# A change to a kernel

A Trainium2 kernel in raw Bass. Each change is traced through the code before it is run; then its result is given, and at the end why.

## The inputs

From the reference program:

~~~python
kernel_name = 'mk_xattn_seq_d4_seqx_r8_0d7540'
~~~

The reference program's inputs, by name, type and shape:

~~~text
x: float32 [8, 128, 128]
ctx_1024: float32 [8, 128, 128]
mask_BxS2_ff1: float32 [8, 128]
L0_xattn_wq: float32 [128, 128]
L0_xattn_wk: float32 [128, 128]
L0_xattn_wv: float32 [128, 128]
L0_xattn_wo: float32 [128, 128]
L0_xattn_bo: float32 [128]
L0_xattn_ln_gamma: float32 [128]
L0_xattn_ln_beta: float32 [128]
L1_xattn_wq: float32 [128, 1024]
L1_xattn_wk: float32 [128, 1024]
L1_xattn_wv: float32 [128, 1024]
L1_xattn_wo: float32 [1024, 128]
L1_xattn_norm_w: float32 [128]
L2_xattn_qkv_w: float32 [384, 128]
L2_xattn_sa_out_w: float32 [128, 128]
L2_xattn_sa_out_b: float32 [128]
L2_xattn_r_w1: float32 [128, 128]
L2_xattn_r_b1: float32 [128]
L2_xattn_r_w2: float32 [1, 128]
L2_xattn_r_b2: float32 [1]
L2_xattn_ca_in_w: float32 [384, 128]
L2_xattn_ca_in_b: float32 [384]
L2_xattn_ca_out_w: float32 [128, 128]
L2_xattn_ca_out_b: float32 [128]
L2_xattn_ff_w1: float32 [512, 128]
L2_xattn_ff_b1: float32 [512]
L2_xattn_ff_w2: float32 [128, 512]
L2_xattn_ff_b2: float32 [128]
L2_xattn_n1_g: float32 [128]
L2_xattn_n1_b: float32 [128]
L2_xattn_n2_g: float32 [128]
L2_xattn_n2_b: float32 [128]
L2_xattn_n3_g: float32 [128]
L2_xattn_n3_b: float32 [128]
L3_xattn_Wq: float32 [16, 128, 8]
L3_xattn_bq: float32 [16, 8]
L3_xattn_Wk: float32 [16, 128, 8]
L3_xattn_bk: float32 [16, 8]
L3_xattn_Wv: float32 [16, 128, 8]
L3_xattn_bv: float32 [16, 8]
L3_xattn_Wo: float32 [128, 128]
L3_xattn_bo: float32 [128]
L3_xattn_gamma: float32 [128]
L3_xattn_beta: float32 [128]
~~~

## The kernel

This version passes the check below. Parts that the changes do not touch are left out, as marked.

~~~python
from contextlib import ExitStack
import numpy as np
import concourse.bass as bass
from concourse import mybir
P = 128
B = 8
T = B * P
HALF = T // 2
H = 16
E = 8
HD = 64
NT = H * HD // P
FF = 512
BLOCK = 64
STEPS = B + 1
SLOT = 160
F32 = mybir.dt.float32
BF16 = mybir.dt.bfloat16
ACT = mybir.ActivationFunctionType
ALU = mybir.AluOpType
AX = mybir.AxisListType
Q_SLOTS = (0, 0, 0, 1, 1, 2)
K_SLOTS = (0, 1, 2, 0, 1, 0)
ROW_ZERO = E * len(Q_SLOTS)
ROW_KEY = 64
ROW_MAX = 96
# ... lines 27 to 35 stand in the diff
for _m in MATS:
    MAT_AT[_m] = (_at, _at + WIDTH.get(_m, P))
    _at += WIDTH.get(_m, P)
N_MAT = _at
COLS = ["norm_w", "n1_g", "n1_b", "n2_g", "n2_b", "n3_g", "n3_b", "bq_c", "bk_c", "bq_3", "bk_3",
        "r_b1", "r_w2", "r_b2", "f_b0", "f_b1", "f_b2", "f_b3"]
ROWS = ["bo_0", "g_0", "b_0", "bo_2", "bv_c", "bo_c", "b_ff", "bv_3", "bo_3", "g_3", "b_3"]
def build(nc, xt_d, x_d, ctxt_d, mask_d, wmat_d, wcol_d, wrow_d, out_d):
    ctx = ExitStack()
    with ctx:
        def sb(name, shape, dt=F32):
            return ctx.enter_context(nc.sbuf_tensor(name, shape, dt))
        sems = {}
        def sem(name):
            if name not in sems:
                sems[name] = ctx.enter_context(nc.semaphore(name))
            return sems[name]
        wmat = sb("wmat", [P, N_MAT])
        wcol = sb("wcol", [P, len(COLS)])
        wrow = sb("wrow", [P, len(ROWS) * P])
        x = sb("x", [P, B, P])
        resid = sb("resid", [P, B, P])
        xn = sb("xn", [P, B, P])
        xnT = sb("xnT", [P, T])
        ctxT = sb("ctxT", [P, T])
        pad = xn[:, :, :].rearrange("p b t -> p (b t)")
        stackA = sb("stackA", [P, H * T], BF16)
        stackB = sb("stackB", [P, H * T], BF16)
        region = sb("region", [P, 8832])
        parts = sb("parts", [P, 6, T], BF16)
        rest = sb("rest", [P, 4, HALF])
        rest4 = rest[:, :, :].rearrange("p (w g) n -> p w g n", w=2)
        probs = sb("probs", [P, 2, T])
        vall = sb("vall", [P, B, P])
        vpad = sb("vpad", [P, 2, 4, SLOT])
        opad = sb("opad", [P, SLOT])
        onorm = sb("onorm", [P, 2, P])
        rsum = sb("rsum", [P, 2, P])
        maxs = sb("maxs", [P, 2, H])
        mres = sb("mres", [P, 2, 2, H])
        mparts = sb("mparts", [P, 2, 3, H], BF16)
        mrow = sb("mrow", [3 * H, 2, P], BF16)
        stats6 = sb("stats6", [P, B, 6])
        stats = sb("stats", [P, B, 2])
        rstd = sb("rstd", [P, B])
        half_ = sb("half_", [P, B])
        small = sb("small", [P, 8])
        keep = sb("keep", [P, 2])
        keepn = sb("keepn", [P, 3, 2])
        identF = sb("identF", [P, P])
        identB = sb("identB", [P, P], BF16)
        causal = sb("causal", [P, 2, HALF], BF16)
        zeros = sb("zeros", [P, T], BF16)
        ones = sb("ones", [P, T], BF16)
        rows = sb("rows", [H, 3, T], BF16)
        stackC = region[:, 0:8192].bitcast(BF16)
        psum = ctx.enter_context(nc.psum_tensor("psum", [P, 8, 512], F32))
        def bank(n, k=1):
            return psum[:, n, :] if k == 1 else psum[:, n:n + k, :].rearrange("p a n -> p (a n)")
        def mat(name):
            return wmat[:, MAT_AT[name][0]:MAT_AT[name][1]]
        def col(name):
            i = COLS.index(name)
            return wcol[:, i:i + 1]
        def row(name, n=1):
            i = ROWS.index(name)
            return wrow[:, i * P:(i + 1) * P].unsqueeze(1).broadcast_to([P, n, P])
        def tok(ap):
            return ap.rearrange("p (b t) -> p b t", t=P)
        class Layer:
            def __init__(self, n, q, k, v, o, scale, kstack, k_in, v_in, bq=None, bk=None, bv=None,
                         self_attn=False, padded=False):
                self.n, self.q, self.k, self.v, self.o = n, q, k, v, o
                self.scale, self.kstack, self.k_in, self.v_in = scale, kstack, k_in, v_in
                self.bq, self.bk, self.bv = bq, bk, bv
                self.self_attn, self.padded = self_attn, padded
                self.prev = None
            PER = dict(q_mm=2, k_mm=2, v_mm=2, q_p0=2, q_p1=2, q_p2=2, k_p0=2, k_p1=2, k_p2=2, q_rest=2,
                       k_rest=2, q_stacked0=96, q_stacked1=96, k_stacked0=96, k_stacked1=96, smax_mm=2 * B,
                       max_done=2 * B, msplit=4 * B, mparts=B, mT_mm=B, mT_read=B, mrow_in0=8 * B, mrow_in1=8 * B,
                       s_mm=2 * B, exp_done=2 * B, pv_mm=2 * B, vpad_in=B, v_out=2, rsum=B, onorm=B,
                       z_mm=B, z_read=B, q_kept=0, k_kept=0)
            def sem(self, what):
                return sem(what)
            def past(self, what):
                return ["L0", "L2", "LC", "L3"].index(self.n) * self.PER[what]
            def before(self, b, n):
                return ["L0", "L2", "LC", "L3"].index(self.n) * B + b >= n
# ... lines 124 to 129 left out
            def bank_of(self, what, g):
                if self.n == "L0":
# ... lines 132 to 135 left out
        L0 = Layer("L0", "q0", "k0", "v0", "o0", E ** -0.5, stackB, pad, ctxT, padded=True)
        L2 = Layer("L2", "q2", "k2", "v2", "o2", P ** -0.5, stackB, xnT, xnT, self_attn=True)
        LC = Layer("LC", "qc", "kc", "vc", "oc", E ** -0.5, stackC, ctxT, ctxT, "bq_c", "bk_c", "bv_c")
        LC.prev = L2
        L3 = Layer("L3", "q3", "k3", "v3", "o3", E ** -0.5, stackB, ctxT, ctxT, "bq_3", "bk_3", "bv_3")
# ... lines 141 to 154 left out
        kept = mat("a1").rearrange("p (w g n) -> p w g n", w=2, g=2)
# ... lines 156 to 171 left out
        def dve_kept(e, L, name, g, src=None):
# ... lines 173 to 175 left out
            e.tensor_tensor(
# ... lines 177 to 179 left out
                ALU.mult).then_inc(L.sem(f"{name}_kept"), 1)
# ... lines 181 to 197 left out
        def sync_stack(e, L, name, g):
            stack = L.kstack if name == "k" else stackA
# ... lines 200 to 208 left out
        def pe_scores_max(e, L, b, half):
# ... lines 210 to 213 left out
            for name, count in (L.extra2 if half else L.extra).get(b, []):
# ... lines 215 to 217 left out
            for s, i, j in heads(half):
                at = (4 * i + j) * T + b * P
                mm = e.matmul(bank(2 * half, 2)[:, s * P:(s + 1) * P], stackA[:, at:at + P],
# ... lines 221 to 233 left out
        def pe_scores(e, L, b, half):
# ... lines 235 to 238 left out
            for s, i, j in heads(half):
                at = (4 * i + j) * T + b * P
                mm = e.matmul(bank(4, 2)[:, s * P:(s + 1) * P], L.kstack[:, at:at + P],
                              stackA[:, at:at + P], start=(s % 4 == 0 or not L.self_attn),
# ... lines 243 to 273 left out
        def pe_attn(e, L, steps, before=None, between=None, after=None):
# ... lines 275 to 320 left out
        def act_attn(e, L, steps, before=None, between=None, after=None):
# ... lines 322 to 335 left out
        def sync_rows(e, L, b):
            e.wait_ge(L.sem("mT_read"), L.past("mT_read") + b + 1)
            e.dma_start(stack_rows(stackA, ROW_MAX, 3)[:, :, b * P:(b + 1) * P], mrow[:, b % 2, :])\
# ... lines 339 to 346 left out
        def pool_attn(e, L, steps, before=None, after=None):
# ... lines 348 to 379 left out
        def dve_norm(e, L, b):
# ... lines 381 to 386 left out
            e.tensor_tensor(onorm[:, b % 2, :], o[:, 0:P], rsum[:, b % 2, :], ALU.mult)\
# ... lines 388 to 402 left out
        def dve_attn(e, L, steps, before=None, between=None, after=None):
# ... lines 404 to 434 left out
        def pool_rstd(e, n, src, kind, eps, b0, nb):
            done = sem(f"rs_{n}")
# ... lines 437 to 444 left out
            e.tensor_scalar(rs, var, eps, None, ALU.add).then_inc(done, 1)
            e.wait_ge(done, count + 1)
            e.tensor_tensor(rs, rs, small[:, 0:1].broadcast_to([P, nb]), ALU.pow).then_inc(done, 1)
        def dve_msq(e, n, src, g):
# ... lines 449 to 451 left out
            e.tensor_tensor(half_[:, at], stats[:, at, 0], stats[:, at, 0], ALU.mult).then_inc(m, 1)
            e.wait_ge(m, 2 * g + 1)
            e.tensor_tensor(half_[:, at], half_[:, at], stats[:, at, 1], ALU.add).then_inc(m, 1)
        def dve_xn(e, n, kind, b0, nb):
            e.wait_ge(sem(f"rs_{n}"), 2 * (b0 // nb) + 2)
            for b in range(b0, b0 + nb):
                if kind == "rms":
                    e.tensor_scalar(xn[:, b, :], x[:, b, :], rstd[:, b:b + 1], None, ALU.mult)\
                     .then_inc(sem(f"xn_{n}"), 1)
                else:
                    e.tensor_scalar(xn[:, b, :], x[:, b, :], stats[:, b, 0:1], rstd[:, b:b + 1],
                                    ALU.subtract, ALU.mult).then_inc(sem(f"xn_{n}"), 1)
# ... lines 464 to 474 left out
        u32 = stackA[:, :].bitcast(F32).rearrange("p (w h k) -> p w h k", w=2, h=H)
        v1 = region[:, 0:B * H * HD].rearrange("p (b n) -> p b n", b=B)
        pT = rest[:, :, :].rearrange("p (a c) n -> p a (c n)", a=2)
        on1 = [resid[:, 2 * t:2 * t + 2, :] for t in range(4)] + \
              [tok(wmat[:, t * 2 * P:(t + 1) * 2 * P]) for t in range(2)] + \
              [xn[:, 4 + 2 * t:6 + 2 * t, :] for t in range(2)]
        z1 = onorm[:, :, :].rearrange("p a q -> p (a q)")
        a1 = mat("a1").rearrange("p (h n) -> p h n", n=P)
        L1 = lambda what: sem(f"{what}_L1")
        def pe_a1(e):
            for g in range(NT // 4):
                if g >= 1:
                    e.wait_ge(sem("a_out"), g)
                for t in range(4):
                    for h in range(2):
                        r = slice(HD * h, HD * h + HD)
                        at = 2 * (4 * g + t)
                        mm = e.matmul(bank(h)[:, t * P:(t + 1) * P], a1[r, at + 1, :], a1[r, at, :],
                                      start=True, stop=True)
                mm.then_inc(sem("a_mm"), 1)
        def act_a1(e):
            for g in range(NT // 4):
                e.wait_ge(sem("a_mm"), g + 1)
                e.copy(a1[:, 8 * g:8 * g + 8, :].rearrange("p (t h) n -> p h t n", h=2),
                       psum[:, 0:2, :].rearrange("p h (t n) -> p h t n", n=P)).then_inc(sem("a_out"), 1)
        def pe_v1(e):
            e.wait_ge(sem("a_out"), NT // 4)
            for n in range(2 * B):
                if n >= 2:
                    e.wait_ge(L1("v_out"), n - 1)
                e.matmul(bank(n % 2), ctxT[:, n // 2 * P:(n // 2 + 1) * P],
                         mat("v1")[:, n % 2 * 512:(n % 2 + 1) * 512], start=True, stop=True)\
                 .then_inc(L1("v_mm"), 1)
        def act_v1(e):
            for n in range(2 * B):
                e.wait_ge(L1("v_mm"), n + 1)
                e.copy(v1[:, n // 2, n % 2 * 512:(n % 2 + 1) * 512], bank(n % 2)).then_inc(L1("v_out"), 1)
        def pe_u1(e, i, g):
# ... lines 513 to 517 left out
            for h in range(2):
                mm = e.matmul(bank(7 if i else g % 2)[:, 2 * h * P:2 * (h + 1) * P], a1[:, 2 * g + h, :],
                              ctxT[:, 2 * i * P:2 * (i + 1) * P], start=True, stop=True)
# ... lines 521 to 546 left out
        def pe_out1(e, b, half):
# ... lines 548 to 552 left out
            for s in range(8):
                t, pp, h = s // 2, s % 2, 8 * half + s
                mm = e.matmul(bank(6)[HD * pp:HD * pp + HD, t * P:(t + 1) * P],
                              v1[:, b, h * HD:(h + 1) * HD], pT[:, half, s * P:(s + 1) * P],
                              start=True, stop=True)
            mm.then_inc(L1("pv_mm"), 1)
        def pe_z1(e, i):
            e.wait_ge(L1("o_out"), 4 * (i + 1))
            for t in range(NT):
                mm = e.matmul(bank(6)[:, 0:2 * P], mat("o1")[:, t * P:(t + 1) * P], on1[t],
# ... lines 563 to 613 left out
        def act_out1(e, b, half):
# ... lines 615 to 624 left out
            else:
                to = tok(wmat[:, 0:4 * P]).rearrange("p (t c) q -> p t c q", c=2)[:, :, bb, :]
# ... lines 627 to 649 left out
                    act_exp1(e, b + 1, 0)
                act_out1(e, b, 0)
                for g in c[2]:
                    act_u1(e, b // 2 + 1, g)
                more(b, 2)
                act_pT1(e, b, 1)
                for g in c[3]:
                    act_u1(e, b // 2 + 1, g)
                more(b, 3)
                act_out1(e, b, 1)
                if b + 1 < B:
                    act_exp1(e, b + 1, 1)
            act_z1(e, B // 2 - 1)
        def dve_max1(e, b, half):
            e.wait_ge(L1("s_mm"), 2 * b + half + 1)
            e.tensor_reduce(maxs[:, b % 2, 8 * half:8 * half + 8],
                            bank(2 * half, 2).rearrange("p (h k) -> p h k", k=P), AX.X, ALU.max, negate=True)\
             .then_inc(L1("max_done"), 1)
        def dve_norm1(e, b, half):
            n = 2 * b + half + 1
            p8 = probs[:, half, :].rearrange("p (h k) -> p h k", k=P)
            sums = mres[:, half, 0, 0:8]
            rec = mres[:, half, 1, 0:8]
            e.wait_ge(L1("exp_done"), n)
            e.tensor_reduce(sums, p8, AX.X, ALU.add).then_inc(L1("sum"), 1)
            e.wait_ge(L1("sum"), n)
            e.reciprocal(rec, sums).then_inc(L1("rec"), 1)
            e.wait_ge(L1("rec"), n)
            e.tensor_tensor(p8, p8, rec.unsqueeze(2).broadcast_to([P, 8, P]), ALU.mult).then_inc(L1("norm"), 1)
        def dve_z1(e, i):
            e.wait_ge(L1("zt_mm"), i + 1)
            xs = x[:, 2 * i:2 * i + 2, :]
            e.tensor_tensor(xs, tok(bank(6)[:, 2 * P:4 * P]), xs, ALU.add).then_inc(L1("z_read"), 1)
            for b in (2 * i, 2 * i + 1):
                dve_stats(e, "L1", b, L1("z_read"), i - b)
        def dve_l1(e, more):
            dve_max1(e, 0, 0)
            dve_max1(e, 0, 1)
            dve_norm1(e, 0, 0)
            for b in range(B):
                if b + 1 < B:
                    dve_max1(e, b + 1, 0)
                dve_norm1(e, b, 1)
                if b >= 2 and b % 2 == 0:
                    dve_z1(e, b // 2 - 1)
                more(b, 0)
                if b + 1 < B:
                    dve_norm1(e, b + 1, 0)
                more(b, 1)
                if b + 1 < B:
                    dve_max1(e, b + 1, 1)
                more(b, 2)
            dve_z1(e, B // 2 - 1)
        hT = mat("a1").rearrange("p (c t) -> p c t", c=4)
        y32 = mat("o1").rearrange("p (g t) -> p g t", g=2)
        def pe_f1(e, g, c):
            e.matmul(bank(c), mat("f1")[:, c * P:(c + 1) * P], xnT[:, g * HALF:(g + 1) * HALF],
                     start=True, stop=True).then_inc(sem("h_mm"), 1)
        def act_f1(e, g, c):
            e.wait_ge(sem("h_mm"), 4 * g + c + 1)
            e.activation(hT[:, c, :], bank(c), ACT.Relu, bias=col(f"f_b{c}")).then_inc(sem("h_out"), 1)
        def pe_f2(e, g):
            e.wait_ge(sem("h_out"), 4 * g + 4)
            for c in range(4):
                mm = e.matmul(bank(0), mat("f2")[:, c * P:(c + 1) * P], hT[:, c, :], start=(c == 0), stop=(c == 3))
            mm.then_inc(sem("f2_mm"), 1)
        def act_f2(e, g):
            e.wait_ge(sem("f2_mm"), g + 1)
            e.copy(y32[:, g, :], bank(0)).then_inc(sem("f2_out"), 1)
        def pe_fturn(e, g):
            e.wait_ge(sem("f2_out"), g + 1)
            for b in range(4):
                mm = e.transpose(bank(1)[:, b * P:(b + 1) * P], y32[:, g, b * P:(b + 1) * P], identF[:, :])
            mm.then_inc(sem("ft_mm"), 1)
        def dve_ff(e, g):
            e.wait_ge(sem("ft_mm"), g + 1)
            e.wait_ge(sem("resid_FF"), g + 1)
            at = slice(4 * g, 4 * g + 4)
            e.tensor_tensor(x[:, at, :], tok(bank(1)), resid[:, at, :], ALU.add).then_inc(sem("ff_read"), 1)
        def done(L, what, n):
# ... lines 730 to 736 stand in the diff
        L3.extra = {0: [("clearedQ0", 32), ("clearedK3", 16), ("ff_read", 2)], 4: [("clearedQ1", 32)]}
        L0.extra2 = {}
        L2.extra2 = {3: [done(L2, "k_kept", 2), done(L2, "q_kept", 2)], 4: [done(L2, "v_out", 2)],
                     5: [done(LC, "k_rest", 1)], 6: [done(LC, "k_rest", 2)], 7: [done(LC, "v_out", 2)]}
        LC.extra2 = {0: [done(LC, "q_rest", 1)], 3: [done(LC, "q_rest", 2)], 4: [done(L3, "k_rest", 1)],
                     5: [done(L3, "k_rest", 2)], 6: [done(L3, "v_out", 2)]}
        L3.extra2 = {0: [done(L3, "q_rest", 1)], 3: [done(L3, "q_rest", 2)]}
        def fill(e, stack, r, n, src, done):
            for k in range(0, n, E):
                m = min(E, n - k)
                e.dma_start(stack_rows(stack, r + k, m), src[0:m * H, :]).then_inc(done, 16)
        def put_row(e, stack, r, n, src, done):
            e.dma_start(stack_rows(stack, r, n), src).then_inc(done, 16)
        def clear_max(e, L, g):
            e.wait_ge(L.sem("s_mm"), L.past("s_mm") + 8 * (g + 1))
            e.dma_start(stack_rows(stackA, ROW_MAX, 4)[:, :, g * HALF:(g + 1) * HALF], zeros[0:4 * H, 0:HALF])\
             .then_inc(sem(f"clearedQ{g}"), 16)
# ... lines 754 to 784 stand in the diff
            e.wait_ge(L1("s_mm"), 2 * B)
            fill(e, stackA, ROW_ZERO, 16, zeros, sem("filledA2"))
            fill(e, stackA, ROW_MAX, 32, zeros, sem("filledA2"))
            fill(e, stackA, ROW_KEY, 32, ones, sem("filledA2"))
            sync_stack(e, L2, "k", 0)
            sync_stack(e, L2, "q", 0)
            e.wait_ge(sem("filledB2"), 16 * 10)
            e.wait_ge(sem("filledA2"), 16 * 10)
            e.wait_ge(sem("rows_done"), 3)
            put_row(e, stackA, ROW_BLOCK, 1, rows[:, 0, :], sem("blockrows"))
            put_row(e, stackA, ROW_KEY, 1, rows[:, 1, :], sem("blockrows"))
            put_row(e, stackB, ROW_KEY, 1, rows[:, 2, :], sem("blockrows"))
            sync_rows(e, L2, 0)
            fill(e, stackC, ROW_ZERO, 16, zeros, sem("filledC"))
            sync_rows(e, L2, 1)
            fill(e, stackC, ROW_KEY, 32, zeros, sem("filledC"))
            sync_rows(e, L2, 2)
            sync_stack(e, L2, "k", 1)
            sync_stack(e, L2, "q", 1)
            sync_rows(e, L2, 3)
            fill(e, stackC, ROW_MAX, 32, ones, sem("filledC"))
            sync_rows(e, L2, 4)
            sync_stack(e, LC, "k", 0)
            sync_rows(e, L2, 5)
            sync_stack(e, LC, "k", 1)
            sync_rows(e, L2, 6)
            sync_rows(e, L2, 7)
            clear_max(e, L2, 0)
            sync_stack(e, LC, "q", 0)
            clear_max(e, L2, 1)
            sync_rows(e, LC, 0)
            sync_rows(e, LC, 1)
            sync_rows(e, LC, 2)
            sync_stack(e, LC, "q", 1)
            put_row(e, stackB, ROW_KEY, 1, zeros[0:H, :], sem("clearedK3"))
            sync_rows(e, LC, 3)
            sync_stack(e, L3, "k", 0)
            sync_rows(e, LC, 4)
            sync_stack(e, L3, "k", 1)
            for b in range(5, B):
                sync_rows(e, LC, b)
            clear_max(e, LC, 0)
            clear_max(e, LC, 1)
            sync_stack(e, L3, "q", 0)
            for b in range(3):
                sync_rows(e, L3, b)
            sync_stack(e, L3, "q", 1)
            for b in range(3, B):
                sync_rows(e, L3, b)
            for b in range(B):
                e.wait_ge(sem("out_ready"), b + 1)
                e.dma_start(out_d[b], xn[:, b, :]).then_inc(sem("stored"), 16)
            e.wait_ge(sem("stored"), 16 * B)
        @block.gpsimd
        def _(e):
# ... lines 840 to 845 stand in the diff
            e.wait_ge(p, 2)
            for m in (identF, identB):
                e.affine_select(out=m[:, :], in_=m[:, :], compare_op=ALU.not_equal, fill=1.0,
                                base=0, pattern=[[-1, P]], channel_multiplier=1).then_inc(c, 1)
            e.memset(vpad[:, :, :, :], 0.0).then_inc(p, 1)
            e.memset(opad[:, :], 0.0).then_inc(p, 1)
            e.memset(small[:, 0:1], -0.5).then_inc(p, 1)
            e.memset(causal[:, :, :], 0.0).then_inc(p, 1)
            e.wait_ge(p, 6)
            e.memset(opad[:, :].rearrange("p (i c) -> p i c", c=40)[:, :, 0:E], 1.0).then_inc(c, 1)
            cz = causal[:, :, :].rearrange("p a (h k) -> p a h k", k=P)
            e.affine_select(out=cz[:, 0], in_=cz[:, 0], compare_op=ALU.is_ge, fill=CAUSAL,
                            base=0, pattern=[[0, 4], [-1, P]], channel_multiplier=1).then_inc(c, 1)
            e.affine_select(out=cz[:, 1], in_=cz[:, 1], compare_op=ALU.is_ge, fill=CAUSAL,
                            base=0, pattern=[[0, 4], [1, P]], channel_multiplier=-1).then_inc(c, 1)
            e.wait_ge(sem("in_rows"), 16)
            for g in range(2):
                pool_resid(e, "L0", "bo_0", g, "in_x", 16)
            def norms0(g):
                pool_rstd(e, "N0", "L0", "ln", 1e-5, 4 * g, 4)
                pool_rstd(e, "T1", "X1", "rms", 1e-6, 4 * g, 4)
            pool_attn(e, L0, B + 3, after=lambda b: norms0(0) if b == 8 else None)
            norms0(1)
            pool_rstd(e, "T2", "L1", "ln", 1e-5, 0, 4)
            e.wait_ge(sem("keep"), 4)
            for n in range(3):
                e.tensor_copy(rows[:, n, :].rearrange("p (b c t) -> p b c t", c=2, t=BLOCK),
                              keepn[0:H, n, :].unsqueeze(1).unsqueeze(3).broadcast_to([H, B, 2, BLOCK]))\
                 .then_inc(sem("rows_done"), 1)
            def during2(b):
                if b == 0:
                    pool_rstd(e, "T2", "L1", "ln", 1e-5, 4, 4)
                    for g in range(2):
                        pool_resid(e, "L2", "bo_2", g, "stats_L1", B)
                if b == 8:
                    pool_resid(e, "LC", "bo_c", 0, "stats_L2", 4)
            def duringC(b):
                if b == 1:
                    pool_rstd(e, "TC", "L2", "ln", 1e-5, 4, 4)
                    pool_resid(e, "LC", "bo_c", 1, "stats_L2", B)
                if b == 8:
                    pool_resid(e, "FF", "b_ff", 0, "stats_LC", 4)
            def first_half(n, src):
                return lambda b: pool_rstd(e, n, src, "ln", 1e-5, 0, 4) if b == 7 else None
            pool_attn(e, L2, STEPS, before=first_half("TC", "L2"), after=during2)
            pool_attn(e, LC, B + 3, before=first_half("TF", "LC"), after=duringC)
            pool_rstd(e, "TF", "LC", "ln", 1e-5, 4, 4)
            pool_resid(e, "FF", "b_ff", 1, "stats_LC", B)
            for g in range(2):
                pool_resid(e, "L3", "bo_3", g, "ff_read", g + 1)
            pool_attn(e, L3, B + 3, before=first_half("N3", "L3"))
            pool_rstd(e, "N3", "L3", "ln", 1e-5, 4, 4)
        @block.tensor
        def _(e):
            e.wait_ge(sem("in_w0"), 16)
            e.wait_ge(sem("in_xT"), 16)
            pe_q(e, L0, 0)
            pe_q(e, L0, 1)
            e.wait_ge(sem("padmul"), 1)
            e.wait_ge(sem("in_ctx"), 16)
            for g in range(2):
                pe_k(e, L0, g)
# ... lines 908 to 914 stand in the diff
                if b == 9:
                    pe_turn(e, "T1", 0, 2)
            def before0(b):
                if b == 10:
                    pe_u1(e, 0, 0)
                    pe_u1(e, 0, 1)
            pe_attn(e, L0, B + 3, before=before0, between=between0)
            for g in range(2, NT):
                pe_u1(e, 0, g)
            e.wait_ge(L0.sem("z_read"), L0.past("z_read") + B)
            e.wait_ge(sem("xnT_T1"), 1)
            def during1(b, place):
                if (b, place) == (0, 0):
                    e.wait_ge(L1("u_out"), NT + 1)
                    pe_turn(e, "T1", 1, 7)
                if (b, place) == (6, 0):
                    e.wait_ge(L1("u_out"), NT * B // 2)
                    pe_turn(e, "T2", 0, 7)
                if (b, place) == (6, 1):
                    e.wait_ge(sem("xnT_T2"), 1)
                    pe_k(e, L2, 0)
                if (b, place) == (6, 2):
                    e.wait_ge(sem("router"), 3)
                    e.matmul(bank(7)[:, 0:2], mat("r1"), small[:, 4:6], start=True, stop=True)\
                     .then_inc(sem("r_mm"), 1)
                if (b, place) == (6, 3):
                    e.wait_ge(sem("r_hidden"), 2)
                    e.matmul(bank(7)[:, 0:2], mat("v1")[:, 0:P], small[:, 6:8], start=True, stop=True)\
                     .then_inc(sem("r_mm"), 1)
                if (b, place) == (7, 0):
                    e.wait_ge(sem("keep"), 1)
                    pe_v(e, L2, 0)
# ... lines 947 to 952 stand in the diff
            def second_half(L, n, b, plain=False):
                if b == 3:
                    e.wait_ge(sem(f"xnT_{n}"), 2)
                    if L.self_attn:
                        pe_k(e, L, 1)
                    pe_q(e, L, 1)
            def next_kv(L, N, b, at):
                if at <= b <= at + 2:
                    free(L, b)
                if b in (at, at + 1):
                    pe_k(e, N, b - at)
                if b == at + 2:
                    pe_v(e, N, 0)
                    pe_v(e, N, 1)
            def turn_second(L, n, b, plain=False):
                if b == 2:
                    free(L, 3)
                    pe_turn(e, n, 1, 2, plain)
            def before2(b):
                second_half(L2, "T2", b)
                if b == 4:
                    free(L2, 4)
                    pe_v(e, L2, 1)
                next_kv(L2, LC, b, 5)
                if b == 8:
                    free(L2, 8)
                    pe_turn(e, "TC", 0, 2)
            def between2(b):
                if b == 8:
                    e.wait_ge(sem("xnT_TC"), 1)
                    pe_q(e, LC, 0)
            def beforeC(b):
                second_half(LC, "TC", b)
                next_kv(LC, L3, b, 4)
                if b == 8:
                    free(LC, 8)
                    pe_turn(e, "TF", 0, 2)
                if b == 9:
                    pe_f2(e, 0)
                if b == 10:
                    pe_fturn(e, 0)
            def betweenC(b):
                if b == 8:
                    e.wait_ge(sem("xnT_TF"), 1)
                    for c in range(4):
                        pe_f1(e, 0, c)
            pe_attn(e, L2, STEPS, before2, between2, lambda b: turn_second(L2, "T2", b))
            pe_attn(e, LC, B + 3, beforeC, betweenC, lambda b: turn_second(LC, "TC", b))
            e.wait_ge(sem("ff_read"), 1)
            pe_turn(e, "T3", 0, 2, plain=True)
            e.wait_ge(sem("xnT_T3"), 1)
            pe_q(e, L3, 0)
            pe_turn(e, "TF", 1, 2)
            e.wait_ge(sem("xnT_TF"), 2)
            for c in range(4):
                if c == 3:
                    e.wait_ge(L3.sem("q_rest"), L3.past("q_rest") + 1)
                pe_f1(e, 1, c)
            pe_f2(e, 1)
            pe_fturn(e, 1)
            pe_attn(e, L3, B + 3, lambda b: second_half(L3, "T3", b), None,
                    lambda b: turn_second(L3, "T3", b, plain=True))
        @block.scalar
        def _(e):
            e.wait_ge(sem("in_cols"), 16)
            for name in "qk":
                for g in range(2):
                    act_p0(e, L0, name, g)
                for g in range(2):
                    act_p1(e, L0, name, g)
            act_a1(e)
            act_v1(e)
            def before0(b):
                if b == 10:
                    act_u1(e, 0, 0)
                    act_u1(e, 0, 1)
            act_attn(e, L0, B + 3, before=before0,
                     between=lambda b: act_turn(e, "T1", 0, 2, "norm_w") if b == 9 else None)
            for g in range(2, NT):
                act_u1(e, 0, g)
            def during1(b, place):
                if (b, place) == (0, 0):
                    act_turn(e, "T1", 1, 7, "norm_w")
                if (b, place) == (6, 0):
                    act_turn(e, "T2", 0, 7, "n1_g", "n1_b")
                if (b, place) == (6, 2):
                    e.wait_ge(sem("r_mm"), 1)
                    e.activation(small[:, 6:8], bank(7)[:, 0:2], ACT.Relu, bias=col("r_b1"))\
                     .then_inc(sem("r_hidden"), 1)
                if (b, place) == (7, 0):
                    act_p0(e, L2, "k", 0)
                if (b, place) == (7, 1):
                    act_p1(e, L2, "k", 0)
                if (b, place) == (7, 2):
                    act_p0(e, L2, "q", 0)
                if (b, place) == (7, 3):
                    act_p1(e, L2, "q", 0)
            act_l1(e, during1)
            def second_half(L, n, b, gain=None, bias=None):
                if b == 3:
                    act_turn(e, n, 1, 2, gain, bias)
                    if L.self_attn:
                        act_p0(e, L, "k", 1)
                    act_p0(e, L, "q", 1)
            def second_rest(L, b):
                if b == 3:
                    if L.self_attn:
                        act_p1(e, L, "k", 1)
                    act_p1(e, L, "q", 1)
            def before2(b):
                second_half(L2, "T2", b, "n1_g", "n1_b")
                if b in (5, 6):
                    act_p0(e, LC, "k", b - 5)
                if b == 8:
                    act_turn(e, "TC", 0, 2, "n2_g", "n2_b")
            def between2(b):
                second_rest(L2, b)
                if b in (5, 6):
                    act_p1(e, LC, "k", b - 5)
                if b == 8:
                    act_p0(e, LC, "q", 0)
                    act_p1(e, LC, "q", 0)
            def beforeC(b):
                second_half(LC, "TC", b, "n2_g", "n2_b")
                if b in (4, 5):
                    act_p0(e, L3, "k", b - 4)
                if b == 8:
                    act_turn(e, "TF", 0, 2, "n3_g", "n3_b")
                if b == 10:
                    act_f2(e, 0)
            def betweenC(b):
                second_rest(LC, b)
                if b in (4, 5):
                    act_p1(e, L3, "k", b - 4)
                if b == 8:
                    for c in range(4):
                        act_f1(e, 0, c)
            act_attn(e, L2, STEPS, before2, between2)
            act_attn(e, LC, B + 3, beforeC, betweenC)
            act_turn(e, "T3", 0, 2)
            act_p0(e, L3, "q", 0)
            act_p1(e, L3, "q", 0)
            act_turn(e, "TF", 1, 2, "n3_g", "n3_b")
            for c in range(4):
                act_f1(e, 1, c)
            act_f2(e, 1)
# ... lines 1099 to 1110 stand in the diff
            e.wait_ge(ps, 3)
            e.tensor_copy(rows[:, 1, :], v).then_inc(ps, 1)
# ... lines 1113 to 1120 stand in the diff
                    dve_rest(e, L0, name, g)
                for g in range(2):
                    dve_p2(e, L0, name, g)
            for g in range(2):
                dve_v(e, L0, g)
            def norm0(g):
                at = slice(4 * g, 4 * g + 4)
                dve_xn(e, "N0", "ln", 4 * g, 4)
                e.wait_ge(sem("xn_N0"), 4 * g + 4)
                e.tensor_tensor(xn[:, at, :], xn[:, at, :], row("g_0", 4), ALU.mult).then_inc(sem("aff"), 1)
                e.wait_ge(sem("aff"), 2 * g + 1)
                e.tensor_tensor(x[:, at, :], xn[:, at, :], row("b_0", 4), ALU.add).then_inc(sem("aff"), 1)
            def input1(g):
                for b in range(4 * g, 4 * g + 4):
                    dve_stats(e, "X1", b, sem("aff"), 2 * g + 1 - b)
                dve_msq(e, "T1", "X1", g)
                dve_xn(e, "T1", "rms", 4 * g, 4)
            def between0(b):
                if b == 8:
                    norm0(0)
                if b == 9:
                    input1(0)
            dve_attn(e, L0, B + 3, between=between0)
            norm0(1)
            input1(1)
            def during1(b, place):
                if (b, place) == (4, 2):
                    dve_xn(e, "T2", "ln", 0, 4)
                if (b, place) == (6, 0):
                    wait_half(e, L2, "k_mm", 0)
                    r = sem("router")
                    e.tensor_copy(kept[:, 1, 0, :], bank(7)).then_inc(r, 1)
                    e.wait_ge(r, 1)
                    e.tensor_reduce(small[:, 2:4], kept[:, 1, 0, 0:P].rearrange("p (c t) -> p c t", c=2),
                                    AX.X, ALU.add).then_inc(r, 1)
                    e.wait_ge(r, 2)
                    e.tensor_scalar(small[:, 4:6], small[:, 2:4], 1.0 / BLOCK, None, ALU.mult).then_inc(r, 1)
                    e.tensor_copy(mat("v1")[:, 0:P], col("r_w2").broadcast_to([P, P])).then_inc(sem("r_hidden"), 1)
                if (b, place) == (6, 2):
                    e.wait_ge(sem("r_mm"), 2)
                    k = sem("keep")
                    e.tensor_scalar(keep[:, :], bank(7)[:, 0:2], col("r_b2"), 0.0, ALU.add, ALU.is_gt).then_inc(k, 1)
                    e.wait_ge(k, 1)
                    e.tensor_scalar(keepn[:, 0, :], keep[:, :], -NEG, NEG, ALU.mult, ALU.add).then_inc(k, 1)
                    e.tensor_scalar(keepn[:, 1, :], keep[:, :], NEG, None, ALU.mult).then_inc(k, 1)
                    e.tensor_scalar(keepn[:, 2, :], keep[:, :], -1.0, 1.0, ALU.mult, ALU.add).then_inc(k, 1)
                    dve_kept(e, L2, "k", 0, kept[:, 1, 0, :])
                if (b, place) == (7, 0):
                    dve_rest(e, L2, "k", 0)
                    dve_v(e, L2, 0)
                if (b, place) == (7, 1):
                    dve_p2(e, L2, "k", 0)
                    dve_kept(e, L2, "q", 0)
                if (b, place) == (7, 2):
                    dve_rest(e, L2, "q", 0)
                    dve_p2(e, L2, "q", 0)
            dve_l1(e, during1)
            def before2(b):
                if b == 2:
                    dve_xn(e, "T2", "ln", 4, 4)
                if b == 3:
                    dve_kept(e, L2, "k", 1)
                    dve_kept(e, L2, "q", 1)
                    dve_rest(e, L2, "k", 1)
                    dve_rest(e, L2, "q", 1)
                if b == 4:
                    dve_v(e, L2, 1)
                if b in (5, 6):
                    dve_rest(e, LC, "k", b - 5)
                if b == 7:
                    dve_v(e, LC, 0)
                    dve_v(e, LC, 1)
            def between2(b):
                if b == 3:
                    dve_p2(e, L2, "k", 1)
                    dve_p2(e, L2, "q", 1)
                if b in (5, 6):
                    dve_p2(e, LC, "k", b - 5)
                if b == 7:
                    dve_xn(e, "TC", "ln", 0, 4)
# ... lines 1201 to 1228 left out
            def output(b0, nb):
                dve_xn(e, "N3", "ln", b0, nb)
                for b in range(b0, b0 + nb):
                    e.wait_ge(sem("xn_N3"), b + 1)
                    e.tensor_tensor(xn[:, b, :], xn[:, b, :], row("g_3")[:, 0, :], ALU.mult).then_inc(sem("aff3"), 1)
# ... lines 1234 to 1244 left out
def kernel(**inputs):
    import concourse.bacc as _bacc
    from concourse.bass_utils import run_bass_kernel_spmd as _run
    a = {k: np.asarray(v) for k, v in inputs.items()}
# ... lines 1249 to 1254 left out
    mats = {
        "q0": by_feature(a["L0_xattn_wq"]), "k0": by_feature(a["L0_xattn_wk"]),
        "v0": a["L0_xattn_wv"], "o0": a["L0_xattn_wo"],
        "q2": by_feature(l2[0:P].T), "k2": by_feature(l2[P:2 * P].T), "v2": l2[2 * P:].T,
        "o2": a["L2_xattn_sa_out_w"].T,
        "qc": by_feature(ca[0:P].T), "kc": by_feature(ca[P:2 * P].T), "vc": ca[2 * P:].T,
        "oc": a["L2_xattn_ca_out_w"].T,
        "q3": by_feature(w3["q"]), "k3": by_feature(w3["k"]), "v3": w3["v"], "o3": a["L3_xattn_Wo"],
        "r1": by_feature(a["L2_xattn_r_w1"]).T,
        "a1": np.stack([a["L1_xattn_wq"].T.reshape(NT, P, P), a["L1_xattn_wk"].T.reshape(NT, P, P)], axis=1)
              .transpose(2, 0, 1, 3).reshape(P, 2 * H * HD), "v1": a["L1_xattn_wv"],
        "o1": a["L1_xattn_wo"].reshape(NT, P, P).transpose(1, 0, 2).reshape(P, NT * P),
        "f1": a["L2_xattn_ff_w1"].T,
        "f2": a["L2_xattn_ff_w2"].T.reshape(4, P, P).transpose(1, 0, 2).reshape(P, FF),
    }
    fb = a["L2_xattn_ff_b1"].reshape(4, P)
    cols = {
# ... lines 1272 to 1274 left out
        "r_b2": np.broadcast_to(a["L2_xattn_r_b2"], (P,)),
# ... lines 1276 to 1285 left out
    arrays = {
# ... lines 1287 to 1290 left out
        "wmat": np.concatenate([mats[m] for m in MATS], axis=1),
        "wcol": np.stack([cols[c] for c in COLS], axis=1),
        "wrow": np.concatenate([rows[r] for r in ROWS]),
# ... lines 1294 to 1296 left out
    for name, v in arrays.items():
        arr[f"in_{name}"] = np.ascontiguousarray(v)
# ... lines 1299 to 1303 left out
~~~

## The check

Each version is built for the chip and then run in the instruction-level simulator with its race detector on. The run must end, and the outputs must be finite and agree with the reference within bounds. A version can fail by a data race, a semaphore race, a deadlock, NaN or inf, wrong values, a read of memory that it has not written, or a refusal by the build. The simulator fills memory that was never written with NaN and refuses most reads of bytes that still belong to an earlier tile. The race detector takes semaphore waits and drains, with what follows from them, as order. Queue order serves between TensorE's matmuls and transposes, except in the row-tile case below; on another engine it does not order a compute instruction's write after an earlier compute instruction's read, whatever the distance. It also counts as data races, when nothing orders them, two engines on one PSUM bank and 32-partition quadrant, reads included; two matmuls from different row tiles of one tiling mode into one bank and quadrant; and two Pool instructions in which different Q7 cores both read or both write the same 16 partitions, the cores being counted from each operand's start partition. A wait on an engine's compute instruction covers its earlier compute instructions. Most reads of SBUF or PSUM bytes last written under another tensor's name are refused, padding included.

## Change 1, to the kernel above

~~~diff
--- before.py
+++ after.py
@@ -27,9 +27,10 @@
 ROW_BLOCK = ROW_MAX + 3
 PAD = -1e10
 NEG = -float(2 ** 30)
+TWO_ONES = float(np.array([0x3F803F80], np.uint32).view(np.float32)[0])
 CAUSAL = -1e30
-MATS = ["q0", "k0", "v0", "o0", "q2", "k2", "v2", "o2", "qc", "kc", "vc", "oc", "q3", "k3", "v3",
-        "o3", "r1", "a1", "v1", "o1", "f1", "f2"]
+MATS = ["q0", "k0", "v0", "o0", "a1", "v1", "q2", "k2", "v2", "o2", "qc", "kc", "vc", "oc", "q3", "k3",
+        "v3", "o3", "r1", "o1", "f1", "f2"]
 WIDTH = {"a1": 2 * H * HD, "v1": H * HD, "o1": H * HD, "f1": FF, "f2": FF}
 MAT_AT = {}
 _at = 0
@@ -730,7 +731,7 @@
             return what, L.past(what) + n
         L0.vall = L2.vall = L3.vall = vall
         LC.vall = tok(mat("v1"))
-        L0.extra = {0: [("filled", 16 * 20), ("padrows", 48), ("v_out_L1", 2 * B), done(L0, "k_rest", 2),
+        L0.extra = {0: [("filled", 16 * 4), ("padrows", 48), ("v_out_L1", 2 * B), done(L0, "k_rest", 2),
                         done(L0, "q_rest", 2), done(L0, "v_out", 2)]}
         L2.extra = {0: [("blockrows", 48)], 2: [("z_read_L1", B // 2)]}
         LC.extra = {0: [("filledC", 16 * 10), ("clearedQ0", 16)], 4: [("clearedQ1", 16)]}
@@ -754,31 +755,30 @@
         block = ctx.enter_context(nc.Block())
         @block.sync
         def _(e):
-            c0 = MAT_AT["q2"][0]
+            c0, c1 = MAT_AT["a1"][0], MAT_AT["q2"][0]
             e.dma_start(xnT[:, :], xt_d).then_inc(sem("in_xT"), 16)
             e.dma_start(wmat[:, 0:c0], wmat_d[:, 0:c0]).then_inc(sem("in_w0"), 16)
             e.dma_start(ctxT[:, :], ctxt_d).then_inc(sem("in_ctx"), 16)
             e.dma_start(pad[:, :], mask_d.partition_broadcast(P)).then_inc(sem("in_mask"), 16)
             e.dma_start(wcol[:, :], wcol_d).then_inc(sem("in_cols"), 16)
-            e.dma_start(x[:, :, :], x_d).then_inc(sem("in_x"), 16)
-            e.dma_start(wrow[:, :], wrow_d.partition_broadcast(P)).then_inc(sem("in_rows"), 16)
-            e.dma_start(wmat[:, c0:N_MAT], wmat_d[:, c0:N_MAT]).then_inc(sem("in_w"), 16)
-            e.wait_ge(sem("consts"), 4)
-            fill(e, stackA, ROW_ZERO, 16, zeros, sem("filled"))
-            fill(e, stackB, ROW_ZERO, 48, zeros, sem("filled"))
-            fill(e, stackA, ROW_KEY, 32, ones, sem("filled"))
+            e.dma_start(wmat[:, c0:c1], wmat_d[:, c0:c1]).then_inc(sem("in_w1"), 16)
+            e.wait_ge(sem("consts"), 2)
+            e.wait_ge(sem("blankB"), 1)
             fill(e, stackB, ROW_MAX, 32, ones, sem("filled"))
-            fill(e, stackA, ROW_MAX, 32, zeros, sem("filled"))
+            e.wait_ge(sem("blankA"), 2)
             sync_stack(e, L0, "q", 0)
             sync_stack(e, L0, "k", 0)
             e.wait_ge(sem("padsplit"), 5)
-            e.wait_ge(sem("filled"), 16 * 20)
             for n in range(3):
                 put_row(e, stackB, ROW_KEY + n, 1, rows[:, n, :], sem("padrows"))
             sync_stack(e, L0, "q", 1)
             sync_stack(e, L0, "k", 1)
+            e.dma_start(x[:, :, :], x_d).then_inc(sem("in_x"), 16)
+            e.dma_start(wrow[:, :], wrow_d.partition_broadcast(P)).then_inc(sem("in_rows"), 16)
             for b in range(B):
                 sync_rows(e, L0, b)
+                if b == 1:
+                    e.dma_start(wmat[:, c1:N_MAT], wmat_d[:, c1:N_MAT]).then_inc(sem("in_w2"), 16)
             e.wait_ge(L0.sem("z_read"), L0.past("z_read") + B)
             fill(e, stackB, ROW_ZERO, 48, zeros, sem("filledB2"))
             fill(e, stackB, ROW_MAX, 32, ones, sem("filledB2"))
@@ -840,6 +840,10 @@
             c = sem("consts")
             e.memset(zeros[:, :], 0.0).then_inc(c, 1)
             e.memset(ones[:, :], 1.0).then_inc(c, 1)
+            e.memset(stackA[:, :].bitcast(F32), 0.0).then_inc(sem("blankA"), 1)
+            e.wait_ge(sem("blankA"), 1)
+            e.memset(stackA[ROW_KEY:ROW_MAX, :].bitcast(F32), TWO_ONES).then_inc(sem("blankA"), 1)
+            e.wait_ge(sem("blankA"), 2)
             p = sem("pre")
             e.memset(identF[:, :], 0.0).then_inc(p, 1)
             e.memset(identB[:, :], 0.0).then_inc(p, 1)
@@ -908,7 +912,7 @@
             for g in range(2):
                 pe_v(e, L0, g)
             e.wait_ge(sem("consts"), 7)
-            e.wait_ge(sem("in_w"), 16)
+            e.wait_ge(sem("in_w1"), 16)
             pe_a1(e)
             pe_v1(e)
             def between0(b):
@@ -947,6 +951,7 @@
                 if (b, place) == (7, 1):
                     e.wait_ge(L2.sem("v_out"), L2.past("v_out") + 1)
                     pe_q(e, L2, 0)
+            e.wait_ge(sem("in_w2"), 16)
             pe_l1(e, during1)
             def free(L, b):
                 e.wait_ge(L.sem("max_done"), L.past("max_done") + 2 * b)
@@ -1099,12 +1104,15 @@
             act_attn(e, L3, B + 3, lambda b: second_half(L3, "T3", b), lambda b: second_rest(L3, b))
         @block.vector
         def _(e):
+            e.memset(stackB[:, :].bitcast(F32), 0.0).then_inc(sem("blankB"), 1)
             e.wait_ge(sem("in_mask"), 16)
             ps = sem("padsplit")
             u = rest[0:H, 0:2, :].rearrange("p a n -> p (a n)")
             v = rest[0:H, 2:4, :].rearrange("p a n -> p (a n)")
             e.tensor_scalar(u, pad[0:H, :], -1.0, -PAD / L0.scale, ALU.add, ALU.mult).then_inc(ps, 1)
             e.wait_ge(ps, 1)
+            e.wait_ge(sem("in_ctx"), 16)
+            e.tensor_tensor(pad[:, :], ctxT[:, :], pad[:, :], ALU.mult).then_inc(sem("padmul"), 1)
             e.tensor_copy(rows[:, 0, :], u).then_inc(ps, 1)
             e.wait_ge(ps, 2)
             e.tensor_tensor(v, u, rows[:, 0, :], ALU.subtract).then_inc(ps, 1)
@@ -1113,8 +1121,6 @@
             e.wait_ge(ps, 4)
             e.tensor_tensor(rows[:, 2, :], v, rows[:, 1, :], ALU.subtract).then_inc(ps, 1)
             e.wait_ge(ps, 5)
-            e.wait_ge(sem("in_ctx"), 16)
-            e.tensor_tensor(pad[:, :], ctxT[:, :], pad[:, :], ALU.mult).then_inc(sem("padmul"), 1)
             e.wait_ge(sem("in_cols"), 16)
             for name in "qk":
                 for g in range(2):
~~~

### Trace

1. The hunks in order.
- Constants: adds `TWO_ONES`; `MATS` moves `a1` and `v1` to just after `o0`.
- `L0.extra`: the `filled` threshold goes from `16 * 20` to `16 * 4`.
- Sync queue: the weight load splits into `in_w0`, `in_w1`, `in_w2`; the `x` and `wrow` loads move later; four of the five first fills go; waits on `blankA` and `blankB` arrive.
- Pool: two memsets of `stackA` with `blankA`.
- TensorE: `in_w` becomes `in_w1`, and a new wait on `in_w2` stands before `pe_l1`.
- VectorE: a memset of `stackB` with `blankB`; the `pad` multiply moves up.

2. Weight offsets. `q0,k0,v0,o0` take columns 0:512. `a1` is 2·16·64 = 2048 wide, so 512:2560; `v1` is 1024, so 2560:3584; `q2` starts at 3584. Thus c0 = 512 and c1 = 3584. The host side stacks `[mats[m] for m in MATS]`, keyed by name, so the data follows. Are there fixed column numbers elsewhere? `on1` and `act_out1` use `wmat[:, 0:4 * P]`, still q0..o0. `kept`, `hT`, `y32` and `LC.vall` go through `mat(...)` and keep their widths.

3. Who reads each slice before it lands? `pe_q`, `pe_k`, `pe_v` of L0 use columns below 512, under `in_w0`. `pe_a1` and `pe_v1` use a1 and v1 and stand after `wait_ge(sem("in_w1"), 16)`; `pe_u1` in step 10 of L0 uses a1, later on the same queue. ACT writes a1 in `act_a1` only after `a_mm`. From 3584 on, the first readers on the page are `mat("o1")` in `pe_z1`, L2's k, v and q weights and `mat("r1")`, all inside `pe_l1(e, during1)`, behind `in_w2`. L0's output projection uses o0. No printed writer touches columns from 3584 on before that; `y32` belongs to the feed-forward part. This closes.

4. Can `in_w2` hang? It is issued after `sync_rows(e, L0, 1)`, whose wait is `mT_read` ≥ 2, produced during L0 attention. TensorE waits for it only after all of L0 attention. No cycle.

5. Can the late `x` and `wrow` loads hang? Pool stops at `wait_ge(sem("in_rows"), 16)` before `pool_attn`. Sync reaches the `wrow` load after `consts` 2, `blankB` 1, `blankA` 2, `padsplit` 5 and four `sync_stack` calls. The Pool increments among these precede its `in_rows` wait. The stacks need projections from TensorE, ACT and VectorE, which wait on `in_w0`, `in_xT`, `padmul`, `in_ctx`, `in_mask`, `in_cols`, all loaded earlier. TensorE's `consts` 7 is met before Pool's `in_rows` wait too. The waits inside `sync_stack` are left out, but its names (`q_p0` to `q_p2`) are produced by those engines. Readers of `x`: `pool_resid(..., "in_x", 16)` names its semaphore. `wrow` is read by VectorE in `norm0`, after `rs_N0` from Pool, which follows `in_rows`.

6. `stackA` contents. Old: zeros on rows 48..63, ones on 64..95, zeros on 96..127, Q parts on 0..47. New: zeros everywhere, then `stackA[ROW_KEY:ROW_MAX, :]` = partitions 64..95 filled. 0x3F803F80 is two bf16 1.0 halves, a normal finite fp32 (about 1.002), exactly held by a Python float, so an fp32 memset stores these bits. The free size is 16·1024 = 16384 bf16 = 8192 fp32, whole words. `u32` already takes the same bitcast. Is a stack row a partition? `stack_rows` is left out, but 48+16+32+32 = 128, `fill` pairs 8 rows with 8·16 source partitions, and the matmul contracts over `stackA[:, at:at + P]`; this fits.

7. Pool hazards. The second memset starts at partition 64, so the check counts core 0 there, against core 4 in the first memset. The Trainium skill's GPSIMD page says consecutive Pool instructions are no barrier between cores. The code has `wait_ge(sem("blankA"), 1)` between, which also covers the earlier `zeros` and `ones` memsets, and `wait_ge(sem("blankA"), 2)` before `identF`. Closed on both sides.

8. Sync's `consts` threshold falls from 4 to 2. The first two increments are `zeros` and `ones`; the third comes from `affine_select` after Pool has waited for `blankA` 2, so no other increment can stand in. `fill(stackB, ROW_MAX, 32, ones)` reads only `ones`: ordered.

9. `stackB` contents. Old: zeros on 48..95, ones on 96..127. New: VectorE zeroes all, then the fill puts ones on 96..127 after `blankB` ≥ 1. `put_row` writes 64..66 after the same wait; these do not overlap rows 96..127, so losing Sync's `filled` wait costs nothing there. K rows 0..47 also follow `blankB`.

10. `filled` totals: 32 rows in steps of 8 is 4 DMAs, 4·16 = 64, exactly `16 * 4`. TensorE waits for the full total, so no partial count is taken. Does the later refill of `stackB` ROW_MAX follow the first fill without Sync's own wait? It stands after `L0.z_read`, reached only through TensorE's L0 scores, which wait for `filled` 64 at step 0. Ordered.

11. Does TensorE's read of `stackA` rows 48..127 follow the Pool memset? Every `sync_stack(L0, "q")` DMA is issued after Sync's `blankA` 2. The wait on `q_stacked` is in omitted lines; the printed `padrows` 48 wait in `L0.extra` gives the same order, since those DMAs are issued after the `blankA` wait as well. `sync_rows` into rows 96..98 also comes after that wait.

12. The moved multiply. `u` reads `pad[0:H, :]` with `ps` 1; `e.wait_ge(ps, 1)` comes next, then `in_ctx`, then the in-place write of `pad`. The write after read is covered by that wait, and `in_mask` was waited before. Later lines read `u`, `v` and `rows` only: `tensor_copy(rows[:, 0, :], u)`, `v = u - rows0`, `rows1 = v`, `rows2 = v - rows1`. `padsplit` still ends at 5. `pad` aliases `xn` under the same tensor name. The first `dve_rest` into `rest` stands behind `ps` 5 as before.

13. Operand legality: VectorE memset of an SBUF fp32 view, Pool memset of an SBUF fp32 view with 32 partitions from 64; neither touches PSUM. No SBUF is added, and the semaphores grow by three names net.

14. Weighing. No fault was found. The riskiest new access is TensorE's read of `stackA` rows that only a Pool memset writes; it closes through Sync's `wait_ge(sem("blankA"), 2)` before the `padrows` DMAs that TensorE awaits. What remains is in left-out lines such as `stack_rows` and `sync_stack`. The forecast is a pass.

Verdict before the run: it passes the check (chance of passing: 88 in 100).

### Result

The version passed the check.

## Why change 1 passed

A near version failed with a data race:

~~~text
RaceCondition: Serialization hazard (Pool instruction with Q7 core 0 writing SBUF partitions 64-79 then Pool instruction with Q7 core 4 writing SBUF partitions 64-79): the earlier instruction is Pool instruction #8 and engine Pool is only synchronized with Pool instructions through #7 when the current instruction issues; two Q7 cores both reading, or both writing, the same 16 SBUF partitions at the same time can corrupt data and hang the Pool engine (seen on trn2 hardware). Make the Pool engine wait for the earlier instruction's completion before it issues the current one.
Earlier instruction:
[cut]
~~~

From that version to this one:

~~~diff
--- before.py
+++ after.py
@@ -844,4 +844,5 @@
             e.wait_ge(sem("blankA"), 1)
             e.memset(stackA[ROW_KEY:ROW_MAX, :].bitcast(F32), TWO_ONES).then_inc(sem("blankA"), 1)
+            e.wait_ge(sem("blankA"), 2)
             p = sem("pre")
             e.memset(identF[:, :], 0.0).then_inc(p, 1)
~~~

The change is most easily broken at Pool's second memset, `e.memset(stackA[ROW_KEY:ROW_MAX, :].bitcast(F32), TWO_ONES)`, which starts at partition 64. With the cores counted from the operand's start, core 0 writes partitions 64-79 there. The next Pool memset, `e.memset(identF[:, :], 0.0)`, starts at partition 0, so its core 4 writes 64-79.

The line that keeps this right is `e.wait_ge(sem("blankA"), 2)` just before `p = sem("pre")`. The near version lacked only that line. Its run failed with core 0, then core 4, writing 64-79, and the message says Pool was synchronized only through instruction #7 when the later one issued. The later instruction is likely the `identF` memset, since the message's listing is cut. The pair does not touch the same bytes; the fault is two cores on the same partitions.

The deciding rule is in the message and in the stated check. The Trainium skill's GPSIMD page says that consecutive Pool instructions are no barrier between Q7 cores. The mirror case, core 4 in the first `stackA` memset then core 0 in the second, is closed by `e.wait_ge(sem("blankA"), 1)`.

The readers of the new contents are ordered too: Sync waits for `blankA` 2 and `blankB` 1, and TensorE waits for `filled` 16 * 4 and `padrows` 48.

The trace in hindsight. The forecast was right. Step 7 decided it: it set core 0 of the partition-64 memset against core 4 of a start-0 memset and named both `blankA` waits, the second of which is the line that the near version lacks. It gave that wait only a short closing, while step 14 ranked the TensorE read of `stackA` as riskiest.

The pass settles, for the simulator, the doubts that rested on left-out lines: the stack layout behind `stack_rows` in step 6, the waits inside `sync_stack` in step 5, the wait on `q_stacked` in step 11, and the readers of late columns in step 3. Whether an unordered pair would corrupt this kernel's data on a chip is not run.

To carry over. When a Pool instruction on a partition slice with a different start is placed among full-partition Pool instructions, count the Q7 cores from each operand's start, and check for a completion wait both before it and after it.
